# A change to a kernel

A Trainium2 kernel in raw Bass. Each change is traced through the code before it is run; then its result is given, and at the end why.

## The inputs

From the reference program:

~~~python
kernel_name = 'mk_hybrid_d1_jaxref_r4_37da21'
~~~

The reference program's inputs, by name, type and shape:

~~~text
L0_attn_a_x: float32 [2, 2048, 256]
L0_attn_a_Wqkv: float32 [256, 192]
L0_attn_a_Wout: float32 [64, 256]
L0_attn_a_bout: float32 [256]
L0_attn_b_Wq: float32 [256, 256]
L0_attn_b_bq: float32 [256]
L0_attn_b_Wk: float32 [256, 256]
L0_attn_b_bk: float32 [256]
L0_attn_b_Wv: float32 [256, 256]
L0_attn_b_bv: float32 [256]
L0_attn_b_Wo: float32 [256, 256]
L0_attn_b_bo: float32 [256]
L0_ffn_ln_gamma: float32 [256]
L0_ffn_ln_beta: float32 [256]
L0_ffn_abel_w: float32 [256, 256]
L0_ffn_abel_b: float32 [256]
L0_ffn_moe_gate_w: float32 [256, 8]
L0_ffn_moe_gate_b: float32 [8]
L0_ffn_ew1: float32 [8, 256, 512]
L0_ffn_eb1: float32 [8, 512]
L0_ffn_ew2: float32 [8, 512, 256]
L0_ffn_eb2: float32 [8, 256]
L0_ffn_gens: float32 [3, 256, 256]
L0_ffn_gc_w: float32 [512, 1]
L0_ffn_gc_b: float32 [1]
~~~

## The kernel

This version passes the check below. Parts that the changes do not touch are left out, as marked.

~~~python
from collections import namedtuple
from contextlib import ExitStack
import concourse.bass as bass
from concourse import mybir
F32, F32R, BF16, I32 = mybir.dt.float32, mybir.dt.float32r, mybir.dt.bfloat16, mybir.dt.int32
ACT, ALU, AX = mybir.ActivationFunctionType, mybir.AluOpType, mybir.AxisListType
P = 128
EPS = 1e-5
BANK = 512
LOWEST = -3.0e38
Early = namedtuple("Early", "first_rows rows_of choose locate turn raise_ residual route logits rank turn_rows")
Projections = namedtuple("Projections", "sync vector gpsimd scalar tensor biases")
Stage = namedtuple("Stage", "sync gpsimd vector scalar tensor norm statistics early scattered")
def build(nc, d, out):
    B, N, C = d["L0_attn_a_x"].shape
    HD = d["L0_attn_a_Wout"].shape[0]
    E, _, H = d["L0_ffn_ew1"].shape
# ... lines 18 to 24 left out
    HC = H // P
    GT = BANK // P
    NG = NT // GT
# ... lines 28 to 37 left out
    with ctx:
# ... lines 39 to 54 left out
        rows = under("rows", [P, 2, 2, (KC + HC) * P], F32)
# ... lines 56 to 58 left out
        low2_in = under("low2_in", [P, LOWS, HC, C], F32)
# ... lines 60 to 62 left out
        ew2 = sb("ew2", [P, HC, E, C])
# ... lines 64 to 100 left out
        low2 = nc.dram_tensor("low2", (E, P, HC * C), F32).ap()
        high2 = nc.dram_tensor("high2", (E, P, HC * C), F32).ap()
# ... lines 103 to 105 left out
        class Arena:
            def __init__(self, flat):
                self.flat, self.at = flat, 0
            def take(self, *shape, dt=F32, rows=P):
                n = 1
                for s in shape:
                    n *= s
                w = n if dt in (F32, I32) else (n + 1) // 2
                v = self.flat[0:rows, self.at:self.at + w]
                self.at += w
                assert self.at <= self.flat.shape[1], self.at
                if dt != F32:
                    v = v.bitcast(dt)
                if len(shape) == 2:
                    v = v.rearrange("p (a b) -> p a b", a=shape[0])
                if len(shape) == 3:
                    v = v.rearrange("p (a b c) -> p a b c", a=shape[0], b=shape[1])
                return v
        def flat(t):
            return t[:].rearrange("p a b -> p (a b)")
        def flat4(t):
            return t[:].rearrange("p a b c -> p (a b c)")
        wqkv = flat(ab)[:, NT * C - KC * 3 * HD:].rearrange("p (c n) -> p c n", c=KC)
        R = flat(xh)[:, 0:KC * C].rearrange("p (c j) -> p c j", c=KC)
        def cols(view, bc):
            return view.unsqueeze(len(view.shape)).to_broadcast(list(view.shape) + [bc])
        HH = HC // 2
        FOLDS = E
        def half(n):
            return n // 2, slice(n % 2 * HH, (n % 2 + 1) * HH)
        def turn_half(pe, n, b):
            e, hs = half(n)
            for c in range(KC):
                for h in range(HH):
                    last = pe.transpose(bank[:, b, (c * HH + h) * P:(c * HH + h + 1) * P],
                                        ew2[:, hs.start + h, e, c * P:(c + 1) * P], ident[:])
            return last
        def fold_half(pe, b, turned, rotation):
            for h in range(HH):
                for c in range(KC):
                    last = pe.matmul(bank[:, b, h * C:(h + 1) * C], turned[:, c, h * P:(h + 1) * P], rotation[:, c, :],
                                     start=(c == 0), stop=(c == KC - 1))
            return last
        def f32r(view):
            return view.bitcast(F32R)
        def psum(b, n=1):
            return bank[:, b:b + n, :].rearrange("p a b -> p (a b)")
        def copy(eng, o, i, scale=1.0):
            return eng.activation(o, i, ACT.Copy, scale=scale)
        def raised(eng, o, i):
            return eng.activation(o, i, ACT.Copy, bias=1.0)
        def weights():
            a = Arena(flat(xh))
            a.take(KC, C)
# ... lines 160 to 214 left out
            with nc.Block() as block:
                @block.sync
                def _(sp):
# ... lines 218 to 226 left out
                    assert len(small) + 3 == SMALL_LOADS
# ... lines 228 to 245 left out
                    for c in range(HC):
                        sp.dma_start(ew2[:, c, :, :], d["L0_ffn_ew2"][:, c * P:(c + 1) * P, :].rearrange("e p h -> p e h")
# ... lines 248 to 433 left out
                def _(pe):
# ... lines 435 to 491 left out
                    pe.wait_ge(w_ew, 16 * (KC + HC))
# ... lines 493 to 517 left out
        def projections():
# ... lines 519 to 542 left out
            def gpsimd(pool):
# ... lines 544 to 556 left out
                assert done == VBIAS
# ... lines 558 to 591 left out
        class Norm:
            def __init__(self, name, arena, ring=2):
                self.ring = ring
                self.st = [arena.take(GT, 6) for _ in range(2)]
                self.sum = [arena.take(GT) for _ in range(ring)]
# ... lines 597 to 602 left out
            def statistics(self, v, n, tiles):
# ... lines 604 to 608 left out
                v.tensor_tensor(self.sum[u], st[:, :, 1], st[:, :, 4], ALU.add).then_inc(self.sums_ok, 1)
# ... lines 610 to 640 left out
        either = route.take(2 * SLOTS)
# ... lines 642 to 671 left out
        def normalised(v, g):
            u = g % 2
            v.wait_ge(ctx_norm.root_ok, g + 1)
            v.scalar_tensor_tensor(ctx_nb[u], ctx_norm.sum[u], -0.5, ctx_norm.root[u][:, 0, :], ALU.mult, ALU.mult
# ... lines 676 to 681 left out
        def first_rows(v):
            normalised(v, 0)
        def context():
            a, ln, lnT, nrm = ctx_arena, ctx_ln, ctx_lnT, ctx_norm
            ln_ok, lnT_ps = ctx_ln_ok, ctx_lnT_ps
            vs = [a.take(GT, HD) for _ in range(2)]
            ks = [a.take(GT * HEADS, DH) for _ in range(2)]
            kmax, ksum = a.take(GT * HEADS), a.take(GT * HEADS)
            cm = [a.take(HD, rows=HD) for _ in range(B)]
            lnT_ok = sem("a_lnT")
            kvq_ps, vq_ok, kmax_ok, ksh_ok = sem("a_kvq_ps"), sem("a_vq"), sem("a_kmax"), sem("a_kshift")
            kexp_ok, ksum_ok, k_ok, ctx_ps = sem("a_kexp"), sem("a_ksum"), sem("a_k"), sem("a_ctx_ps")
            cm_ok, m_ps, ones_ok, m_ok = sem("a_cm"), sem("a_m_ps"), sem("a_ones"), sem("a_m")
            GB = NG // B
            assert B == 2
            fa = Arena(flat(xh)[:, KC * C:])
            ew2T = [fa.take(KC, HH * P) for _ in range(2)]
            fold_T, fold_TS, fold_Y, fold_ok = sem("fold_T"), sem("fold_TS"), sem("fold_Y"), sem("fold_ok")
            high1 = [fa.take(KC, H) for _ in range(2)]
            rest1 = [fa.take(KC, H) for _ in range(2)]
            rest2 = [fa.take(HH, C) for _ in range(4)]
            high1_ok, rest1_ok, ew1_ok, rest2_ok = sem("high1"), sem("rest1"), sem("ew1"), sem("rest2")
            st_high = sem("high2_stored")
            st1 = [sem(f"low1_stored{k}") for k in range(2)]
            st2 = [sem(f"low2_stored{k}") for k in range(4)]
            FY = (3, 7)
            assert FOLDS == NG
            mix = lambda b: bank[0:HD, 6, C:2 * C] if b == 0 else bank[0:HD, FY[0], 0:C]
            with nc.Block() as block:
                @block.sync
                def _(sp):
                    sp.dma_start(turning, R.rearrange("p c j -> p (c j)")).then_inc(st_high, 16)
                    for e in range(E):
                        sp.wait_ge(rest1_ok, KC * (e + 1))
                        sp.dma_start(low1[e], rest1[e % 2].rearrange("p c h -> p (c h)")).then_inc(st1[e % 2], 16)
                        sp.wait_ge(rest2_ok, e + 1)
                        sp.dma_start(low2[e // 2][:, e % 2 * HH * C:(e % 2 + 1) * HH * C], rest2[e % 4].rearrange("p h c -> p (h c)")
                                     ).then_inc(st2[e % 4], 16)
                        if e % 2:
                            sp.dma_start(high2[e // 2].rearrange("p (h c) -> p h c", h=HC), ew2[:, :, e // 2, :]).then_inc(st_high, 16)
                    sp.wait_ge(st_high, 16 * (1 + FOLDS // 2))
                    for k in range(2):
                        sp.wait_ge(st1[k], 16 * E // 2)
                    for k in range(4):
                        sp.wait_ge(st2[k], 16 * FOLDS // 4)
                @block.gpsimd
                def _(pool):
                    nrm.roots(pool, 1)
                    pool.wait_ge(nrm.root_ok, 2)
                    pool.memset(work[HD:HD + 1, 0:T], 1.0).then_inc(ones_ok, 1)
                    pool.wait_ge(ones_ok, 1)
                    for g in range(2, NG):
                        nrm.roots(pool, g)
                    first_norm.roots(pool, 0)
                @block.vector
                def _(v):
                    def masked(b):
                        v.wait_ge(ctx_ps, GB * (b + 1))
                        v.tensor_tensor(cm[b], bank[0:HD, 6, b * HD:(b + 1) * HD], hmask[:], ALU.mult).then_inc(cm_ok, 1)
                    def rest_first(e):
                        v.wait_ge(high1_ok, KC * (e + 1))
                        after(v, st1[e % 2], 16 * (e // 2))
                        for c in range(KC):
                            v.tensor_tensor(rest1[e % 2][:, c], ew1[:, c, e, :], high1[e % 2][:, c], ALU.subtract).then_inc(rest1_ok, 1)
                    def rest_second(n):
                        e, hs = half(n)
                        v.wait_ge(fold_ok, n + 1)
                        after(v, st2[n % 4], 16 * (n // 4))
                        v.tensor_tensor(rest2[n % 4], bank[:, FY[n % 2], :].rearrange("p (h c) -> p h c", h=HH), ew2[:, hs, e, :],
                                        ALU.subtract).then_inc(rest2_ok, 1)
                    def statistics(g):
                        nrm.statistics(v, g, xs[:, g * GT:(g + 1) * GT, :])
                    v.wait_ge(x_in, 16 * 7)
                    statistics(1)
                    for g in range(NG + 1):
                        if g == GB + 2:
                            masked(0)
                        if g >= 1:
                            rest_second(g - 1)
                        if g + 1 < NG:
                            normalised(v, g + 1)
                        if g == NG:
                            attended(v, 0)
                        if g >= 1:
                            h, u = g - 1, (g - 1) % 2
                            kps = bank[:, 4, :].rearrange("p (t x) -> p t x", t=GT)[:, :, 0:HD].rearrange(
                                "p t (h e) -> p t h e", h=HEADS)
                            k4 = ks[u].rearrange("p (t h) e -> p t h e", t=GT)
                            v.wait_ge(kvq_ps, h + 1)
                            v.tensor_reduce(kmax.rearrange("p (t h) -> p t h", t=GT), kps, AX.X, ALU.max).then_inc(kmax_ok, 1)
                            v.wait_ge(kmax_ok, h + 1)
                            after(v, ctx_ps, h - 1)
                            v.tensor_tensor(k4, kps, cols(kmax.rearrange("p (t h) -> p t h", t=GT), DH), ALU.subtract
                                            ).then_inc(ksh_ok, 1)
                        if g + 2 < NG:
                            statistics(g + 2)
                        if g >= 1:
                            v.wait_ge(kexp_ok, h + 1)
                            v.tensor_reduce(ksum, ks[u], AX.X, ALU.add).then_inc(ksum_ok, 1)
                            v.wait_ge(ksum_ok, 2 * h + 1)
                            v.reciprocal(ksum, ksum).then_inc(ksum_ok, 1)
                            v.wait_ge(ksum_ok, 2 * h + 2)
                            v.tensor_tensor(ks[u], ks[u], cols(ksum, DH), ALU.mult).then_inc(k_ok, 1)
                            rest_first(g - 1)
                    masked(1)
                    attended(v, 1)
                @block.scalar
                def _(act):
                    def turn(n):
                        act.wait_ge(fold_T, n + 1)
                        after(act, fold_Y, n - 1)
                        copy(act, ew2T[n % 2].rearrange("p c h -> p (c h)"), bank[:, 2, :]).then_inc(fold_TS, 1)
                    def high_first(e, o, signal):
                        for c in range(KC):
                            copy(act, f32r(o[:, c]), ew1[:, c, e, :]).then_inc(signal, 1)
                    def folded(n):
                        e, hs = half(n)
                        act.wait_ge(fold_Y, n + 1)
                        copy(act, f32r(ew2[:, hs, e, :]), bank[:, FY[n % 2], :].rearrange("p (h c) -> p h c", h=HH)).then_inc(fold_ok, 1)
                    def mixed(b):
                        act.wait_ge(m_ps, b + 1)
                        copy(act, ctxm[0:HD, b, :], mix(b), HD ** -0.5).then_inc(m_ok, 1)
                    for g in range(NG + 1):
                        if g < NG:
                            u = g % 2
                            act.wait_ge(lnT_ps, g + 1)
                            after(act, kvq_ps, g - 1)
                            copy(act, lnT[u].rearrange("p c n -> p (c n)"), psum(0, 2)).then_inc(lnT_ok, 1)
                            turn(g)
                            after(act, rest1_ok, KC * (g - 1))
                            high_first(g, high1[g % 2], high1_ok)
                        if g == GB + 2:
                            mixed(0)
                        if g >= 1:
                            h, u = g - 1, (g - 1) % 2
                            act.wait_ge(kvq_ps, h + 1)
                            after(act, ctx_ps, h - 1)
                            copy(act, qT[0:HD, h * BANK:(h + 1) * BANK], bank[0:HD, 5, :]).then_inc(vq_ok, 1)
                            act.wait_ge(ksh_ok, h + 1)
                            copy(act, vs[u], bank[:, 4, :].rearrange("p (t x) -> p t x", t=GT)[:, :, HD:2 * HD]).then_inc(vq_ok, 1)
                            act.activation(ks[u], ks[u], ACT.Exp).then_inc(kexp_ok, 1)
                        if g < NG:
                            folded(g)
                        if g >= 1:
                            act.wait_ge(rest1_ok, KC * g)
                            high_first(g - 1, ew1[:, :, g - 1, :], ew1_ok)
                    mixed(1)
                @block.tensor
                def _(pe):
                    def turn(n):
                        after(pe, fold_TS, n)
                        turn_half(pe, n, 2).then_inc(fold_T, 1)
                    def fold(n):
                        pe.wait_ge(fold_TS, n + 1)
                        after(pe, rest2_ok, n - 1)
                        fold_half(pe, FY[n % 2], ew2T[n % 2], R).then_inc(fold_Y, 1)
                    def product(b):
                        pe.wait_ge(cm_ok, b + 1)
                        pe.matmul(mix(b), cm[b], wout[:], start=True, stop=True, skip_group_check=True).then_inc(m_ps, 1)
                    for g in range(NG + 2):
                        if g == NG:
                            pe.wait_ge(lnT_ok, NG)
                            pe.wait_ge(m_ok, 1)
                            pe.wait_ge(ones_ok, 1)
                            attend(pe, 0)
                        if g < NG:
                            u = g % 2
                            pe.wait_ge(ln_ok, GT * (g + 1))
                            after(pe, lnT_ok, g)
                            for c in range(KC):
                                for t in range(GT):
                                    last = pe.transpose(bank[:, c, t * P:(t + 1) * P], ln[u][:, t, c * P:(c + 1) * P],
                                                        ident[:])
                            last.then_inc(lnT_ps, 1)
                            turn(g)
                        if g == GB + 2:
                            product(0)
                        if 1 <= g <= NG:
                            h, u = g - 1, (g - 1) % 2
                            pe.wait_ge(lnT_ok, h + 1)
                            after(pe, ksh_ok, h)
                            after(pe, vq_ok, 2 * h)
                            for t in range(GT):
                                for c in range(KC):
                                    pe.matmul(bank[:, 4, t * 2 * HD:(t + 1) * 2 * HD], lnT[u][:, c, t * P:(t + 1) * P],
                                              wqkv[:, c, HD:3 * HD], start=(c == 0), stop=(c == KC - 1))
                            for c in range(KC):
                                last = pe.matmul(bank[0:HD, 5, :], wqkv[:, c, 0:HD], lnT[u][:, c, :],
                                                 start=(c == 0), stop=(c == KC - 1))
                            last.then_inc(kvq_ps, 1)
                        if g < NG:
                            fold(g)
                        if g >= 2:
                            h, u = g - 2, (g - 2) % 2
                            b = h // GB
                            if h == GB:
                                pe.wait_ge(m_ok, 1)
                            pe.wait_ge(k_ok, h + 1)
                            pe.wait_ge(vq_ok, 2 * (h + 1))
                            for t in range(GT):
                                last = pe.matmul(bank[0:HD, 6, b * HD:(b + 1) * HD], vs[u][:, t, :],
                                                 ks[u].rearrange("p (t h) e -> p t (h e)", t=GT)[:, t, :],
                                                 start=(h % GB == 0 and t == 0), stop=(h % GB == GB - 1 and t == GT - 1), skip_group_check=True)
                            last.then_inc(ctx_ps, 1)
                    product(1)
                    pe.wait_ge(vq_ok, 2 * NG)
                    attend(pe, 1)
        def mixture(r):
            at = T if r == 0 else T - 2 * KC * BANK
            xT = Arena(work[:, at:at + 2 * KC * BANK])
            xT = [xT.take(KC, BANK) for _ in range(2)]
            bias = Arena(work[:, at:at + E * C]).take(E, C)
            a = first_small if r == 0 else Arena(work[:, SMALL:WORK - ROUTE])
            nrm = first_norm if r == 0 else Norm("f1", a, NG)
            nb = [a.take(2, GT) for _ in range(2)]
            c1 = [a.take(GT) for _ in range(2)]
            m1, m2, i1 = (a.take(GT) for _ in range(3))
            posf = a.take(2, GT)
# ... lines 900 to 917 left out
            assert rt.at <= T - 2 * 3 * BYP * P
            dg = [dg.take(3 * BYP, P) for _ in range(2)]
            ntile, tincl, ends = rt.take(E), rt.take(E), rt.take(E)
            assert rt.at <= TABLES_AT
# ... lines 922 to 929 left out
            assert (SLOTS + 1) % RING == 0
            late = Arena(work[:, LATE_AT:T])
            assert rt.at <= LATE_AT or r == 1
            late_R, late_T = late.take(KC, C), [late.take(KC, HH * P) for _ in range(2)]
            late_rest = [late.take(HH, C) for _ in range(2)]
            x = Arena(flat(xh))
            x.take(2 * 2 * (KC + HC) * P)
# ... lines 937 to 945 left out
            assert RING == DUMPS
            LATE_FOLDS = 2 * E - FOLDS if r == 0 else 0
            ALONG = 3
            fold_bank = lambda n: 7 if n >= ALONG and n % 2 else 1
            assert RING == 4 and GT == HC == 2 * KC
            assert 3 * 2 * CW <= (E - 1) * C and 2 * 2 * CW <= (E - 1) * H
            res_flat = [ew2[:].rearrange("p a e c -> p a (e c)")[:, :, q * 2 * CW:(q + 1) * 2 * CW] for q in range(RING - 1)
                        ] + [ew1[:].rearrange("p a e h -> p a (e h)")[:, :, 0:2 * 2 * CW]]
            res = [v.rearrange("p a (t k c) -> p a t k c", k=2, c=CW) for v in res_flat]
            def result_row(g, t, k):
                v = res[g % RING]
                return v[:, t // v.shape[2], t % v.shape[2], k, 0:C]
            s = lambda name: sem(f"m{r}_" + name)
            if r == 0:
                fold_T, fold_TS, fold_Y, fold_ok, rest_ok = s("fold_T"), s("fold_TS"), s("fold_Y"), s("fold"), s("fold_rest")
                turning_ld, late_high = s("rotation_loaded"), s("late_high_stored")
                late_st = [s(f"late_low{k}_stored") for k in range(2)]
            nb_ok, xh_ok, res_ok = s("nb"), s("xh"), s("res")
            xT_ps, xT_ok, ab_ps, gelu_ok, lg_ok = s("xT_ps"), s("xT"), s("dense_ps"), s("gelu"), s("logits")
            cnt_ok, rank_ps, pos_ok, slot_ok, rows_ok = (s("cnt"), s("rank_ps"), s("pos"), s("slot"), s("rows"))
            run_ok, d_ok, ed_ok = s("run"), s("d"), s("ed")
            zab_ok = s("zab")
            lg_ps = s("logits_ps")
            tables_ok, padded = s("tables"), s("padded")
            LANES = 2 if r == 1 else 1
            scat = [s(f"scattered{k}") for k in range(LANES)]
            GROUP_IN = 16 * 2 * GT
            SCATTERED = GROUP_IN * NG // LANES
            TAILS, TEXP, TROW, DONE, READY = range(1, 6)
            LANDED = READY + r
            SURE = EARLY_GROUPS + 2
            counted = bank[:, 6, 2 * GT * E:2 * GT * E + NG * E]
            x_ld = [s(f"x_loaded{k}") for k in range(RING)]
            if r == 1:
                x_first, x_next = s("x_first"), s("x_next")
            y_st = [s(f"y_scattered{k}") for k in range(RING)]
            past = r * SLOTS
            out_past = r * (SLOTS + 1) + 1
            spot_ok, back_ok, zy_ok, y_ok = loop_sems["spot"], loop_sems["back"], loop_sems["zy"], loop_sems["y"]
            xrT_ps, xhigh_ok, xrT_ok, up_ps, hid_ok = (loop_sems["xrT_ps"], loop_sems["xhigh"], loop_sems["xrT"], loop_sems["up_ps"],
                                                       loop_sems["hid"])
            hidT_ps, hhigh_ok, hidT_ok, dn_ps = loop_sems["hidT_ps"], loop_sems["hhigh"], loop_sems["hidT"], loop_sems["down_ps"]
            low_ld = s("weights_loaded")
            bias_ok = s("bias")
            WEIGHTS = 48 if r == 1 else 32
            spilled = [s(f"spilled{k}") for k in range(4)]
            BACK = 32
            RETURNED = ((xs, xs_out), (ab, ab_out)) if r == 1 else ((xs, xs_out),)
            if r == 1:
                y_ld = [(spilled[k], BACK + 32, 16 if k < RING - 1 else 32) for k in range(RING)]
                z_ok, ez_ok, gate_ok, x2_ok, o_st = s("z"), s("ez"), s("gate"), s("x2"), s("stored")
                xe_ps, xe_ok = s("first_xT_ps"), s("first_xT")
# ... lines 998 to 1003 left out
            assert GT == 4
# ... lines 1005 to 1015 left out
            else:
                assert GT == HC and 3 * CW <= (E - LOWS) * C
                spare = ew2[:].rearrange("p h e c -> p h (e c)")[:, :, LOWS * C:]
# ... lines 1019 to 1036 left out
            def normalise(v, g):
# ... lines 1038 to 1040 left out
                for k in range(2):
                    v.scalar_tensor_tensor(nb[u][:, k, :], nrm.sum[q], -0.5, nrm.root[q][:, k, :], ALU.mult, ALU.mult
# ... lines 1043 to 1092 left out
            def vector(v):
# ... lines 1094 to 1099 left out
                def rest_late(n):
                    e, hs = half(FOLDS + n)
                    v.wait_ge(fold_ok, n + 1)
                    after(v, late_st[n % 2], 16 * (n // 2))
                    v.tensor_tensor(late_rest[n % 2], bank[:, fold_bank(n), :].rearrange("p (h c) -> p h c", h=HH), ew2[:, hs, e, :],
                                    ALU.subtract).then_inc(rest_ok, 1)
                LATE = {NG - 4: (0,), NG - 3: (1,), NG - 2: (2, 3)} if r == 0 else {NG - 3: (0,), NG - 2: (1,)}
                IN_LOOP = (2, 3, 4) if r == 1 else ()
                assert NG == 8
# ... lines 1109 to 1115 left out
                for g in range(EARLY_GROUPS, NG):
# ... lines 1117 to 1129 left out
                    if r == 0 and g >= NG - 2:
                        rest_late(g - NG + 2)
# ... lines 1132 to 1135 left out
                if r == 0:
                    rest_late(2)
# ... lines 1138 to 1157 left out
                def groups_needed():
# ... lines 1159 to 1161 left out
                    then(v, v.tensor_copy(counts, counted.rearrange("p (g e) -> p g e", g=NG)))
                    then(v, v.tensor_tensor(sums, counts.unsqueeze(1).to_broadcast([P, RING, NG, E]),
                                            of_tile.unsqueeze(2).to_broadcast([P, RING, NG, E]), ALU.mult))
                    then(v, v.tensor_reduce(so_far, sums, AX.X, ALU.add))
                    then(v, v.tensor_tensor(last_row, last_row, so_far[:, :, NG - 1], ALU.min))
                    then(v, v.tensor_tensor(so_far, so_far, cols(last_row, NG), ALU.is_lt))
                    then(v, v.tensor_reduce(short, so_far.rearrange("p k g -> p g k"), AX.X, ALU.max))
                    then(v, v.tensor_reduce(halves, short.rearrange("p (a b) -> p b a", b=2), AX.X, ALU.add))
                    then(v, v.tensor_scalar(halves[:, 1:2], halves[:, 1:2], 1.0, None, ALU.add))
                    then(v, v.tensor_scalar(needed[:, 0:1], halves[:, 1:2], float((SURE + 1) // 2), float(GROUP_IN), ALU.max, ALU.mult))
                    v.tensor_scalar(needed[:, 1:2], halves[:, 0:1], float(SURE // 2), float(GROUP_IN), ALU.max, ALU.mult
                                    ).then_inc(tables_ok, 1)
                if r == 1:
                    groups_needed()
                    then(v, v.memset(yrs[:, :, C + 1:], 0.0))
                then(v, v.memset(used_by_ring[:, SLOTS:], 0.0))
                then(v, v.tensor_reduce(in_ring, used_by_ring.rearrange("p (q k) -> p k q", k=RING), AX.X, ALU.add))
                v.tensor_scalar(landed, in_ring, 16.0, None, ALU.mult).then_inc(tables_ok, 1)
                def token_weights():
                    v.wait_ge(ed_ok, 1)
                    then(v, v.tensor_scalar(wts[:, :, 0], dtop, 1.0, None, ALU.add))
                    then(v, v.reciprocal(wts[:, :, 0], wts[:, :, 0]))
                    then(v, v.tensor_tensor(wts[:, :, 1], dtop, wts[:, :, 0], ALU.mult))
                if r == 0:
                    token_weights()
                    for p in range(NG // 2, NG):
                        rest_late(3 + p - NG // 2)
                        dense_gate(ORDER[p])
                    for n in range(3 + NG // 2, LATE_FOLDS):
                        rest_late(n)
                    v.wait_ge(zab_ok, NT)
                else:
                    for p in range(ROUTED, NG):
                        dense_gate(ORDER[p])
                in_loop = [(ORDER[p], t) for p in IN_LOOP for t in range(0, GT, 2)]
                def aside(j):
                    if isinstance(j, int) and 1 <= j <= len(in_loop):
                        g, t = in_loop[j - 1]
                        dense_gate(g, range(t, t + 2))
                    if r == 1 and isinstance(j, int) and j == len(in_loop):
                        token_weights()
                        v.wait_ge(zab_ok, NT)
                def copy_x(j, k, turn):
                    v.wait_ge(xhigh_ok, past + j + 1)
                    since(v, up_ps, j - 1)
                    q = xrT[k % 2]
                    v.scalar_tensor_tensor(f32r(q[:, 1]), bank[:, k % 2, 0:C], 1.0, q[:, 0], ALU.add, ALU.subtract).then_inc(xrT_ok, 1)
                def route_back(j, k, turn):
                    b = k % RING
                    after(v, y_st[b], 16 * turn)
                    e = texpf[:, j:j + 1] if isinstance(j, int) else texpf[:, bass.ds(j, 1)]
                    v.scalar_tensor_tensor(spot[b], xr[b][:, C + 1:], -2.0 * P * b, xr[b][:, C:C + 1], ALU.max, ALU.add
                                           ).then_inc(spot_ok, 1)
# ... lines 1215 to 1217 left out
                def results_part(j, k, turn):
# ... lines 1219 to 1221 left out
                    after(v, y_st[k], 16 * turn)
# ... lines 1223 to 1229 left out
                def step(j, k, turn):
                    if not is_last(j):
                        copy_x(j + 1, k + 1, turn)
# ... lines 1233 to 1236 left out
                    if not isinstance(j, int) or j >= 1:
                        results_part(j - 1, (k - 1) % RING, turn if k >= 1 else turn - 1)
                        gate_part(j - 1, k - 1)
                    if not is_last(j):
                        route_back(j + 1, k + 1, turn + (k + 1) // RING)
                    aside(j)
                assert len(in_loop) < FIRST
# ... lines 1244 to 1281 left out
                        last_tile(g - 1, 2)
                        v.wait_ge(ez_ok, g + 1)
                        then(v, v.tensor_scalar(gate[u], z[u], 1.0, None, ALU.add))
                        then(v, v.reciprocal(gate[u], gate[u]))
                        after(v, dg_ok, 2 * (g - 1))
                        v.tensor_tensor(gw2[u], wts[:, tiles(g), :], cols(gate[u], 2), ALU.mult).then_inc(gate_ok, 1)
                        v.tensor_tensor(shut[u], z[u], gate[u], ALU.mult).then_inc(gate_ok, 1)
                        for h in range(2):
                            whole(g - 2, h)
                    else:
                        for k in range(3):
                            last_tile(g - 1, k)
                        for h in range(2):
                            whole(g - 2, h)
            def gpsimd(pool):
                for g in range(1, 3) if r == 0 else range(4):
                    nrm.roots(pool, g)
                for h in range(NG):
                    pool.wait_ge(rows_ok, 2 * (h + 1))
                    pool.wait_ge(slot_ok, h + 1)
                    if r == 1:
                        after(pool, scat[h % LANES], GROUP_IN * (h // LANES))
                    for t in range(h * GT, (h + 1) * GT):
                        if r == 0 and t == h * GT + HALF and h + 3 < NG:
                            nrm.roots(pool, h + 3)
                        for k in range(2):
                            pool.indirect_dma_start(out=xg, out_offset=bass.IndirectOffsetOnAxis(ap=slot[:, k, t:t + 1], axis=0),
                                                    in_=place[h][:, t - h * GT, :], in_offset=None).then_inc(scat[h % LANES], 16)
                    if r == 1 and h + 4 < NG:
                        nrm.roots(pool, h + 4)
                pool.wait_ge(tables_ok, TROW)
                pool.wait_ge(padded, 16 * E)
                for q in scat:
                    pool.wait_ge(q, SCATTERED)
                def fetch(j):
                    at = pool.value_load(trow[0:1, j:j + 1], min_val=0, max_val=E * REGION)
                    pool.dma_start(xr[j % RING], xg[bass.ds(at, P), :]).then_inc(x_ld[j % RING], 16)
                if r == 0:
                    for j in range(RING):
                        fetch(j)
                for j in range(SLOTS):
                    if j + RING < SLOTS:
                        pool.wait_ge(back_ok, past + j + 1)
                        fetch(j + RING)
                    pool.wait_ge(zy_ok, past + j + 1)
                    pool.wait_ge(back_ok, past + j + 1)
                    pool.indirect_dma_start(out=yg, out_offset=bass.IndirectOffsetOnAxis(ap=back[j % RING], axis=0),
                                            in_=yr[j % RING], in_offset=None).then_inc(y_st[j % RING], 16)
            def sync(sp):
                def spill(p):
                    g = ORDER[p]
                    sp.wait_ge(res_ok, GT * (g + 1))
# ... lines 1334 to 1339 left out
                def fetch_weights(e):
# ... lines 1341 to 1347 left out
                    sp.dma_start(low2_in[:, e % LOWS].rearrange("p h c -> p (h c)"), low2[e]).then_inc(low_ld, 16)
                    if r == 1:
                        sp.dma_start(ew2[:, :, e, :], high2[e].rearrange("p (h c) -> p h c", h=HC)).then_inc(low_ld, 16)
                assert E == NG
                EARLY = 2 if r == 0 else 1
                def store_fold(n):
                    e, hs = half(FOLDS + n)
                    sp.wait_ge(rest_ok, n + 1)
                    sp.dma_start(low2[e][:, hs.start * C:hs.stop * C], late_rest[n % 2].rearrange("p h c -> p (h c)")).then_inc(late_st[n % 2], 16)
# ... lines 1357 to 1363 left out
                def first_rows_in():
                    sp.wait_ge(tables_ok, READY)
                    sp.wait_ge(padded, 16 * E)
                    there = [sp.value_load(needed[0:1, k:k + 1], min_val=GROUP_IN * (SURE // 2), max_val=SCATTERED) for k in range(2)]
                    at = sp.value_load(trow[0:1, 0:1], min_val=0, max_val=E * REGION)
                    for q, many in zip(scat, there):
# ... lines 1370 to 1388 left out
                        if p > LOWS:
                            fetch_weights(p - LOWS)
                    elif r == 0:
                        store_fold(p - NG + 2)
                if r == 0:
                    sp.wait_ge(tables_ok, TAILS)
                    pad()
                for n in range(2, LATE_FOLDS):
                    store_fold(n)
                if r == 0:
                    sp.wait_ge(x_ld[RING - 1], 16)
                else:
                    sp.wait_ge(x_next, 16 * (RING - 1))
                for e in range(EARLY, LOWS):
                    fetch_weights(e)
                sp.wait_ge(tables_ok, LANDED)
                if r == 1:
                    for q in scat:
                        sp.wait_ge(q, SCATTERED)
                if r == 0:
                    for k in range(2):
                        sp.wait_ge(late_st[k], 16 * LATE_FOLDS // 2)
                for e in range(LOWS, E):
                    fetch_weights(e)
                    if r == 0:
                        spill_dense(e)
                        sp.wait_ge(fold_ok, LATE_FOLDS)
                        sp.dma_start(high2[e].rearrange("p (h c) -> p h c", h=HC), ew2[:, :, e, :]).then_inc(late_high, 16)
                if r == 0:
                    prepared.sync(sp)
                y = yg[0:2 * T, :].rearrange("(t p k) c -> p t (k c)", p=P, k=2)
                def returned(g):
                    for o, i in RETURNED:
                        sp.dma_start(o[:, tiles(g), :].rearrange("p t c -> p (t c)"), i[g]).then_inc(spilled[g], 16)
                def results_in(g):
                    v = res_flat[g % RING]
                    if v.shape[1] == GT:
                        sp.dma_start(v, y[:, tiles(g), :]).then_inc(y_ld[g % RING][0], 16)
                    else:
                        for a in range(v.shape[1]):
                            t = g * GT + a * HALF
                            sp.dma_start(v[:, a].rearrange("p (t x) -> p t x", x=2 * CW), y[:, t:t + HALF, :]).then_inc(y_ld[g % RING][0], 16)
                for g in range(LOWS - 1):
                    sp.wait_ge(dn_ps, sp.value_load(done[0:1, g + LOWS:g + LOWS + 1], min_val=out_past, max_val=out_past + SLOTS))
                    returned(g)
                if r == 0:
                    sp.wait_ge(zab_ok, NT)
                    for k in range(LOWS - 1):
                        sp.wait_ge(spilled[k], BACK + 32)
                last_used = [sp.value_load(landed[0:1, k:k + 1], min_val=16 * ((2 * T // P) // RING), max_val=16 * len(range(k, SLOTS, RING)))
                             for k in range(RING)]
                for k in range(RING):
# ... lines 1441 to 1451 left out
                if r == 0:
                    sp.wait_ge(late_high, 16 * (E - FOLDS // 2))
# ... lines 1454 to 1478 left out
            def scalar(act):
# ... lines 1480 to 1483 left out
                def folded_late(n):
                    e, hs = half(FOLDS + n)
                    act.wait_ge(fold_Y, n + 1)
                    copy(act, f32r(ew2[:, hs, e, :]), bank[:, fold_bank(n), :].rearrange("p (h c) -> p h c", h=HH)).then_inc(fold_ok, 1)
# ... lines 1488 to 1512 left out
                for n in range(ALONG, LATE_FOLDS):
                    if n + 1 < LATE_FOLDS:
# ... lines 1515 to 1520 left out
                def step(j, k, turn):
# ... lines 1522 to 1584 left out
            def tensor(pe):
                def turn_late(n):
                    after(pe, fold_TS, n)
                    turn_half(pe, FOLDS + n, 0).then_inc(fold_T, 1)
# ... lines 1589 to 1653 left out
                for n in range(ALONG, LATE_FOLDS):
                    if n + 1 < LATE_FOLDS:
# ... lines 1656 to 1658 left out
                if r == 0:
                    pe.wait_ge(fold_ok, LATE_FOLDS)
# ... lines 1661 to 1671 left out
                def turn_x(j, k, turn):
                    if r == 1 and isinstance(j, int) and j < RING:
                        pe.wait_ge(*((x_next, 16 * (RING - 1)) if j else (x_first, 16)))
                    else:
                        pe.wait_ge(x_ld[k % RING], turn * 16 + (16 if r == 0 else 0))
# ... lines 1677 to 1688 left out
                def turn_h(j, k):
                    pe.wait_ge(hid_ok, past + j + 1)
                    since(pe, hidT_ok, j - 1)
                    for c in range(HC):
                        last = pe.transpose(bank[:, 4 + k % 2, c * P:(c + 1) * P], hid[k % 2][:, c * P:(c + 1) * P], ident[:])
                    last.then_inc(hidT_ps, 1)
                def down_first(j, k, e):
                    pe.wait_ge(hidT_ok, past + j + 1)
                    since(pe, y_ok, j - 1)
                    down_part(k, e, range(HC // 2))
                def down_part(k, e, some):
                    o = bank[:, 6 + k % 2, 0:C]
                    return split(o, hidT[k % 2], some, lambda c: ew2[:, c, bass.ds(e, 1), :],
                                 lambda c: low2_in[:, bass.ds(e % LOWS, 1), c, :], some[-1] == HC - 1)
                def down_second(j, k, e):
                    down_part(k, e, range(HC // 2, HC)).then_inc(dn_ps, 1)
                kept = [pe.alloc_register(f"m{r}_expert{q}") for q in range(2)]
                def run_tiles(run):
# ... lines 1707 to 1710 left out
                    for j, k, turn in run:
                        behind = before is not None
                        ahead = up(j, k, e, [] if is_last(j) else [j + 1])
                        if not is_last(j):
                            turn_x(j + 1, k + 1, turn + (k + 1) // RING)
# ... lines 1716 to 1744 left out
        def attention(from_it, after_it):
# ... lines 1746 to 1755 left out
            spare = Arena(flat4(ew2)[:, E * HC * C // 2:])
# ... lines 1757 to 1766 left out
            assert w.at <= SMALL
# ... lines 1768 to 1782 left out
            assert KC * C == BANK and KC == 2
# ... lines 1784 to 1820 left out
            def vector(v):
# ... lines 1822 to 1858 left out
                def normalise(g):
                    u = g % 2
                    v.wait_ge(nrm.root_ok, g + 1)
                    v.scalar_tensor_tensor(nb, nrm.sum[u], -0.5, nrm.root[u][:, 0, :], ALU.mult, ALU.mult).then_inc(nb_ok, 1)
# ... lines 1863 to 2062 left out
            def tensor(pe):
# ... lines 2064 to 2113 left out
                def turn(n, c):
                    k = at[n, c]
                    after(pe, pT_ok, k - 1)
                    for q in range(blocks(n, c)):
                        last = pe.transpose(bank[:, 4 + k % 2, q * P:(q + 1) * P],
                                            prob[n % 2][:, (c * GT + q) * P:(c * GT + q + 1) * P], ident[:])
                    last.then_inc(pT_ps, 1)
# ... lines 2121 to 2131 left out
                def weigh_row(n):
                    turned = n % BT // GT + 1
                    for c in range(turned):
                        weigh(n, c)
                        if c + 2 < turned:
                            turn(n, c + 2)
# ... lines 2138 to 2145 left out
                for n in range(NR + 1):
                    g, q = ahead(n)
                    early = n - EARLY_FROM if EARLY_FROM <= n < EARLY_FROM + EARLY else None
                    if n >= 1:
                        pe.wait_ge(exp_ok, n)
                        for c in range(min(2, (n - 1) % BT // GT + 1)):
                            turn(n - 1, c)
                        if n == NR:
                            after_it.early.turn_rows(pe, 0)
                    if early is not None:
                        after_it.early.turn(pe, early, 0)
# ... lines 2157 to 2163 left out
                    elif n < NR:
# ... lines 2165 to 2182 left out
                        if early is not None:
                            after_it.early.turn(pe, early, 1)
# ... lines 2185 to 2246 left out
~~~

## The check

Each version is built for the chip and then run in the instruction-level simulator with its race detector on. The run must end, and the outputs must be finite and agree with the reference within bounds. A version can fail by a data race, a semaphore race, a deadlock, NaN or inf, wrong values, a read of memory that it has not written, or a refusal by the build. The simulator fills memory that was never written with NaN and refuses most reads of bytes that still belong to an earlier tile. The race detector takes semaphore waits and drains, with what follows from them, as order. Queue order serves between TensorE's matmuls and transposes, except in the row-tile case below; on another engine it does not order a compute instruction's write after an earlier compute instruction's read, whatever the distance. It also counts as data races, when nothing orders them, two engines on one PSUM bank and 32-partition quadrant, reads included; two matmuls from different row tiles of one tiling mode into one bank and quadrant; and two Pool instructions in which different Q7 cores both read or both write the same 16 partitions, the cores being counted from each operand's start partition. A wait on an engine's compute instruction covers its earlier compute instructions. Most reads of SBUF or PSUM bytes last written under another tensor's name are refused, padding included.

## Change 1, to the kernel above

~~~diff
--- before.py
+++ after.py
@@ -970,6 +970,7 @@
             LANES = 2 if r == 1 else 1
             scat = [s(f"scattered{k}") for k in range(LANES)]
             GROUP_IN = 16 * 2 * GT
+            IN_FLIGHT = 4
             SCATTERED = GROUP_IN * NG // LANES
             TAILS, TEXP, TROW, DONE, READY = range(1, 6)
             LANDED = READY + r
@@ -1305,6 +1306,9 @@
                         if r == 0 and t == h * GT + HALF and h + 3 < NG:
                             nrm.roots(pool, h + 3)
                         for k in range(2):
+                            issued = 2 * (t - h * GT) + k
+                            if issued >= IN_FLIGHT:
+                                pool.wait_ge(scat[h % LANES], GROUP_IN * (h // LANES) + 16 * (issued - IN_FLIGHT + 1))
                             pool.indirect_dma_start(out=xg, out_offset=bass.IndirectOffsetOnAxis(ap=slot[:, k, t:t + 1], axis=0),
                                                     in_=place[h][:, t - h * GT, :], in_offset=None).then_inc(scat[h % LANES], 16)
                     if r == 1 and h + 4 < NG:
~~~

### Trace

1. The diff has two hunks.
   - Hunk 1 adds a Python constant, `IN_FLIGHT = 4`, in `mixture`. It touches no buffer.
   - Hunk 2, in `mixture`'s `gpsimd`, adds `issued = 2 * (t - h * GT) + k` and, for `issued >= 4`, a Pool wait on `scat[h % LANES]`. The wait stands before the indirect DMA that writes `xg` from `place[h]`. It touches semaphore `scat` only, with no new operand, bank or tile.

2. Numbers: `assert GT == 4` gives `GROUP_IN = 16 * 2 * GT = 128`, eight DMAs a group, and `issued` runs 0..7. `NG == 8`. For r=0, `LANES = 1` and `SCATTERED = 1024`. For r=1, `LANES = 2` and `SCATTERED = 512` per lane. Waits arise at issued 4, 5, 6, 7 with increments 16, 32, 48, 64 above the group's base `GROUP_IN * (h // LANES)`.

3. Can a wait ask for more than was issued, and hang? At r=0, h=0, issued=4, DMAs 0..3 have been issued, worth 64, and the wait asks 16. At issued=7 seven have been issued, worth 112, and it asks 64. At h=3, issued=4, 28 have been issued, worth 448, against 384+16=400. At h=7, issued=7, 63 have been issued, worth 1008, against 896+64=960. At r=1, h=7, lane 1 has base 128*3=384 and asks at most 448, with 384+112=496 issued. The target never exceeds what is already issued, and no DMA depends on a later Pool instruction. No deadlock follows.

4. Does the index pair the wait with the right lane? The increment is `.then_inc(scat[h % LANES], 16)`, the same semaphore, and lane h%2 has had exactly h//2 earlier groups. The base is right in both rounds.

5. Which increments can meet the wait? At r=0, h=0, issued=4, the wait is `scat[0] >= 16`. DMAs 0, 1, 2 and 3 all carry +16 on `scat[0]`, and no wait stands between them. All four may be in flight, so DMA 2 finishing first meets the 16, as do mixed parts of several. The Trainium skill's DMA page says a DMA's 16 engines finish independently, each posting +1, and that with two DMAs in flight on one semaphore a wait can pass before the earlier one has landed. It asks for one semaphore per in-flight slot. Issue order on Pool's queue is therefore not completion order. The wait meant as "DMA 0 is done" can be met by other increments.

6. Could an earlier order make it unique? At issued=5 the wait is for 32 with up to 80 posted, again ambiguous. In the middle, at r=0, h=3, issued=4, the target is 400 with 448 issued; at issued 0..3 there is no new wait, so the previous group's last four may also be open, up to eight in flight. The last trip has 960 against 1008. Each new wait leaves three or more DMAs open on its semaphore.

7. Is r=1 different? There `after(pool, scat[h % LANES], GROUP_IN * (h // LANES))` drains the lane before its next group: at h=2 the lane has had 8 DMAs worth 128 and the wait is 128, the full count, which only all of them can meet. That cleans the start of a group, but then issued=4 asks base+16 with base+64 issued, and the same ambiguity returns.

8. How do the untouched waits on `scat` compare? `pool.wait_ge(q, SCATTERED)` is the full total. `first_rows_in` takes `needed` values that are multiples of `GROUP_IN`, and its loop body is left out; the two lanes with the drained group make such a boundary full for the group before it. Those printed waits land on complete counts; the added ones do not.

9. Is data disturbed? The waits only slow Pool; `slot`, `place` and `xg` are the same operands. Nothing consumes the pacing as data order, since readers still wait on totals. The values would stay right, so neither F nor G follows. Memory accesses gain no new overlap.

10. Weighing: hang, wrong values and memory races find no support. The added wait at r=0, h=0, issued=4 is met by any of four unordered DMA increments, on every schedule as a matter of structure. The forecast is a semaphore race there; the remaining doubt is whether the checker treats one Pool queue's DMA increments as ordered.

Verdict before the run: it fails with a semaphore race (chance of passing: 10 in 100).

### Result

The version failed with a semaphore race.

~~~text
SemaphoreRace: Pool (I-2466) waits for semaphore $155 m0_scattered0 >= 16, which can be met by Pool (I-2452) (incremented it to 16) and also by Pool (I-2461) (incremented it to 64): on hardware the wait may pass after either.
~~~

## Trying a fix

Step 5 found this fault: the wait `m0_scattered0 >= 16` is the one at r=0, h=0, issued=4. The message's increments to 16 and 64 fit the first and fourth of its open DMAs. A wait must ask for all the increments issued on its lane.

~~~diff
--- before.py
+++ after.py
@@ -1308,6 +1308,6 @@
                         for k in range(2):
                             issued = 2 * (t - h * GT) + k
-                            if issued >= IN_FLIGHT:
-                                pool.wait_ge(scat[h % LANES], GROUP_IN * (h // LANES) + 16 * (issued - IN_FLIGHT + 1))
+                            if issued % IN_FLIGHT == 0:
+                                after(pool, scat[h % LANES], GROUP_IN * (h // LANES) + 16 * issued)
                             pool.indirect_dma_start(out=xg, out_offset=bass.IndirectOffsetOnAxis(ap=slot[:, k, t:t + 1], axis=0),
                                                     in_=place[h][:, t - h * GT, :], in_offset=None).then_inc(scat[h % LANES], 16)
~~~

At issued 0 and 4 the target equals everything already issued on the lane: 128 times `h // LANES`, plus 0 or 64. Every posted increment is needed, and later ones follow the wait, so nothing else can meet it. At most four DMAs stay open per lane. No target exceeds what was issued, so Pool cannot hang itself. The zero target at h=0 uses `after`, as printed code already does. Little other risk remains. Chance of passing: 94 in 100.

The patched version passed the check.

The run confirms that the race is gone; nothing was run on a chip. The patch cures it and sets a bound of four per lane, which the change did not have, but gives up the sliding window: the fifth scatter waits for all four before it. The group-start wait, new for r=0, was not tested alone; the race did not need it. "A wait must ask for all the increments" is too strong: a semaphore per in-flight slot would also serve.

## Why change 1 failed

The deciding rule is the check's own, as the message words it: different increments must not be able to meet one wait when nothing orders them.

Before the change, the printed Pool waits on the scatters asked for whole counts: `SCATTERED` at the end and, at r=1, the `after(...)` that drains a lane before its next group.

On a chip the wait could really pass early, so it would not prove that the first scatter landed. The code shows no value depending on it; the harm is thus to the intended bound alone (not run).

The trace in hindsight. Step 5 decided it, with the exact semaphore and target that the message prints. Step 6 is false in "up to eight in flight": at r=0, h=3, `issued` = 4 up to 128 of the 448 increments may be outstanding, and since they may be spread, even one lagging engine can leave all 28 scatters unfinished. Step 9 is false in "readers still wait on totals": at r=1 `first_rows_in` loads `needed`, whose `min_val` is `GROUP_IN * (SURE // 2)` and need not be the 512 total; how it waits is left out, so step 8's account of that loop is a guess in part. Neither changes the outcome. The first result settles step 10's doubt: scatters issued on one Pool queue are not taken as completing in order. The patched version fits this, since its waits ask for every increment issued on the lane. Steps 3 and 4 recount correctly.

To carry over. When a change adds a wait for part of a DMA semaphore's count, list every increment already issued on that semaphore: if several unordered DMAs could supply the value, it identifies none of them. Wait for the full count issued so far, or give each DMA that must be told apart its own semaphore. Increments ordered after the wait, or after the increments it counted, do no harm.
